# A change to a kernel

A Trainium2 kernel in raw Bass. Each change is traced through the code before it is run; then its result is given, and at the end why.

## The inputs

From the reference program:

~~~python
kernel_name = 'mk_adaln_ffn_d2_seqx_r8_c5d1bc'
~~~

The reference program's inputs, by name, type and shape:

~~~text
x: float32 [64, 32, 512]
cond_128: float32 [64, 128]
fside_S_0: float32 [32]
L0_cond_W0: float32 [128, 128]
L0_cond_b0: float32 [128]
L0_cond_W1: float32 [128, 128]
L0_cond_b1: float32 [128]
L0_cond_W2: float32 [128, 8]
L0_cond_b2: float32 [8]
L0_cond_weight: float32 [8, 32, 32, 1]
L0_cond_bias_k: float32 [8, 32]
L0_ffn_gate_w: float32 [8, 512]
L0_ffn_base_w: float32 [512, 512]
L0_ffn_base_b: float32 [512]
L0_ffn_lora_A: float32 [8, 16, 512]
L0_ffn_lora_B: float32 [8, 512, 16]
L1_cond_weight: float32 [32, 8, 9]
L1_cond_c_weight: float32 [32, 128]
L1_ffn_router_w: float32 [4, 512]
L1_ffn_A: float32 [4, 16, 512]
L1_ffn_B: float32 [4, 512, 16]
~~~

## The kernel

This version passes the check below. Parts that the changes do not touch are left out, as marked.

~~~python
from contextlib import ExitStack
import concourse.bass as bass
from concourse import mybir
F32 = mybir.dt.float32
F32R = mybir.dt.float32r
ALU = mybir.AluOpType
ACT = mybir.ActivationFunctionType
AX_X = mybir.AxisListType.X
P = 128
G = 4
TG = 4
C = 32
BT = P // C
D = 512
DC = D // P
NB = 64
TT = G * TG
TOK = TG * P
K0 = 8
# ... lines 20 to 24 left out
LG = ER0 + E0
PJ = ER1 + E1
QE, QO = 5, 4
NE, NO = QE * PJ, QO * PJ
TAPS = QE + QO
KB = 64 + K0
SCALE0 = 32.0 / 16.0
SCALE1 = 16.0 / 16.0 ** 0.5
A_COND, A_W0, A_W1, A_W2, A_B0, A_B1, A_B2, A_MB, A_N = 0, 64, 192, 320, 328, 329, 330, 338, 466
S_CTX, S_FS, S_BB, S_N = 0, 128, 129, 133
def two_layer_mixer(nc: bass.Bass, xT, early, wrep, lgw, wT, lbT, az, tapw, b1T, side, out):
    with ExitStack() as ctx:
        def sb(name, shape, dt=F32):
            return ctx.enter_context(nc.sbuf_tensor(name, shape, dt))
        def sem(name):
            return ctx.enter_context(nc.semaphore(name))
        ident = sb("ident", [P, P])
        ones = sb("ones", [P, P])
# ... lines 43 to 45 left out
        early_s = sb("early_s", [P, A_N])
        wrep_s = sb("wrep_s", [P, C, K0])
        side_s = sb("side_s", [P, S_N])
# ... lines 49 to 52 left out
        az_s = x1_flat[:, 1, 0:4 * NE].rearrange("p (m h e) -> p m h e", m=2, h=2)
# ... lines 54 to 58 left out
        zf = out_flat[:, 0:2 * TAPS * PJ].rearrange("p (a e) -> p a e", a=2)
        ZF_CHUNKS = -(-2 * TAPS * PJ // TOK)
        s_sb = sb("s_sb", [P, 2, NE])
        ue = s_sb
        late = sb("late", [P, 2 * TG * PJ + TG * ER1])
        pj_ctx = late[:, 0:TG * PJ].rearrange("p (t e) -> p t e", e=PJ)
        pj = late[:, TG * PJ:2 * TG * PJ].rearrange("p (t e) -> p t e", e=PJ)
        mw = late[:, 2 * TG * PJ:].rearrange("p (t e) -> p t e", e=ER1)
        agg = late[:, 0:TT * C].rearrange("p (t o) -> p t o", o=C)
        h1T = sb("h1T", [P, NB])
        h2T = sb("h2T", [P, NB])
        att_m = sb("att_m", [NB, 1])
        att_e = sb("att_e", [NB, K0])
        att_s = sb("att_s", [NB, 1])
        att_r = sb("att_r", [NB, 1])
        att_n = sb("att_n", [NB, K0])
        att_d = sb("att_d", [NB, TT, K0])
        tile_of = sb("tile_of", [NB, TT])
# ... lines 77 to 83 stand in the diff
        lg_sum = sb("lg_sum", [P, LG])
        pj_sum = sb("pj_sum", [P, PJ])
        row_w = sb("row_w", [P, D], F32R)
        row_b = sb("row_b", [96, TOK], F32R)
        base_h = sb("base_h", [P, DC, D], F32R)
        base_l = sb("base_l", [P, DC, D], F32R)
        lb_h = sb("lb_h", [P, D], F32R)
# ... lines 91 to 113 left out
        obc = xs_flat[0:K0, :].rearrange("k (b o) -> k b o", o=C)
        xsh = sb("xsh", [P, 2, TOK], F32R)
        xsl = sb("xsl", [P, 2, TOK], F32R)
        zh = sb("zh", [P, TG, TAPS, PJ], F32R)
        zl = sb("zl", [P, TG, TAPS, PJ], F32R)
        mwT = sb("mwT", [P, TOK], F32R)
        prods = [place[:, 0:TG * C * K0].rearrange("p (t o k) -> p t o k", t=TG, o=C)
                 for place in (p0[:, :, :].rearrange("p t d -> p (t d)"), x1_flat[:, 0, :])]
        ud = x1_flat[:, 0, 2 * TOK:2 * TOK + 2 * NO].rearrange("p (h e) -> p h e", h=2)
        def x1_parts(i):
            return (x1Th, x1Tl) if i < G - 1 else (xTh, xTl)
        def sum_parts(i):
            return (xsh, xsl) if i < G - 1 else (base_h[:, 0:2, :], base_l[:, 0:2, :])
# ... lines 127 to 132 stand in the diff
                        eq=eq[:, 0:TG * e * e].rearrange("p (t e f) -> p t e f", t=TG, f=e), rank=sb(f"rank{n}", [P, TG, e]),
                        dif=sb(f"dif{n}", [P, TG, e]), ex=sb(f"ex{n}", [P, TG, e]),
                        kept=sb(f"kept{n}", [P, TG, e]), tot=sb(f"tot{n}", [P, TG]),
                        inv=sb(f"inv{n}", [P, TG]), w=sb(f"w{n}", [P, TG, e]))
        gate0 = gate_tiles(0, E0)
        gate1 = gate_tiles(1, E1)
        ps = ctx.enter_context(nc.psum_tensor("ps", [P, 8, 512], F32))
        Y = (0, 1, 0, 1)
        DLT = (0, 1, 2, 3)
        XLG = (0, 1)
        LGM = (6, 0)
# ... lines 144 to 150 stand in the diff
            return slice(t * P, (t + 1) * P)
        def lg_cols(t):
            return slice(t % 2 * LG, (t % 2 + 1) * LG)
        consts, const_step, place_step, place_ok, warm_ok, zero_ok = (
            sem(n) for n in ("consts", "const_step", "place_step", "place_ok", "warm_ok", "zero_ok"))
        in_early, in_wrep, in_lgw, in_side, in_lb, in_az, in_tap, in_b1 = (
            sem(f"in_{n}") for n in ("early", "wrep", "lgw", "side", "lb", "az", "tap", "b1"))
        in_base = [sem(f"in_base{c}") for c in range(DC)]
        xT_in = [[sem(f"xT_in{a}{c}") for c in range(DC)] for a in range(2)]
# ... lines 160 to 167 stand in the diff
                             "tap_hi", "tap_lo", "b1_hi", "b1_lo"))
        lgsum_mm, lgsum_ok, bsum_mm, bsum_hi, bsum_lo, ctx_mm, ctx_ok, pjsum_mm, pjsum_ok, pj_ctx_ok = (
            sem(n) for n in ("lgsum_mm", "lgsum_ok", "bsum_mm", "bsum_hi", "bsum_lo", "ctx_mm", "ctx_ok",
                             "pjsum_mm", "pjsum_ok", "pj_ctx_ok"))
        x_hi, x_lo, xl_mm, xl_ok, p0_mm, p0_ok, lg_mm, lg_ok = (
            sem(n) for n in ("x_hi", "x_lo", "xl_mm", "xl_ok", "p0_mm", "p0_ok", "lg_mm", "lg_ok"))
        gate0_step, dif0_ok, ex0_ok, lw_ok, lwT_mm, lwT_hi, lwT_lo = (
            sem(n) for n in ("gate0_step", "dif0_ok", "ex0_ok", "lw_ok", "lwT_mm", "lwT_hi", "lwT_lo"))
        y_mm, x1_ok, x1_hi, x1_lo, xs_ok, xs_hi, xs_lo = (
            sem(n) for n in ("y_mm", "x1_ok", "x1_hi", "x1_lo", "xs_ok", "xs_hi", "xs_lo"))
        s_mm, u_mm, v_mm, s_ok, ze_ok, zo_ok, ze_hi, zo_hi, ze_lo, zo_lo, z_last = (
            sem(n) for n in ("s_mm", "u_mm", "v_mm", "s_ok", "ze_ok", "zo_ok", "ze_hi", "zo_hi", "ze_lo", "zo_lo", "z_last"))
# ... lines 180 to 185 stand in the diff
                return ps[rows, MWT, 0:TG // 2 * P].rearrange("p (q n) -> p q n", n=P)
            return mwT[rows, :].rearrange("p (q a n) -> p q a n", a=2, n=P)[:, :, a, :]
        def x1_part(i, n):
            hi, lo = x1_parts(i)
            if i < G - 1:
                return x1T[:, i % 2, :, cols(n)], hi[:, :, cols(n)], lo[:, :, cols(n)]
            return x1T[:, i % 2, n, :], hi[:, n, :], lo[:, n, :]
# ... lines 193 to 197 left out
            return x1T[:, i % 2, 2 * n, :], x1T[:, i % 2, 2 * n + 1, :], xs_last[:, n, :], hi[:, n, :], lo[:, n, :]
        block = ctx.enter_context(nc.Block())
        @block.sync
        def _(sp):
            def load_xT(g, c):
                sp.dma_start(xT_s[:, g % 2, c, :], xT[g, :, c, :]).then_inc(xT_in[g % 2][c], 16)
            sp.dma_start(early_s[:, :], early).then_inc(in_early, 16)
# ... lines 205 to 217 stand in the diff
                if g + 2 < G:
                    for c in range(DC):
                        sp.wait_ge(x1_ok, DC * g + c + 1)
                        load_xT(g + 2, c)
                if g:
                    for c in range(DC):
                        sp.wait_ge(out_ok, DC * (g - 1) + c + 1)
                        sp.dma_start(out[g - 1, :, c, :], outb[:, c, :]).then_inc(out_done[c], 16)
            for c in range(DC):
                sp.wait_ge(out_ok, DC * (G - 1) + c + 1)
                sp.dma_start(out[G - 1, :, c, :], outb[:, c, :]).then_inc(out_done[c], 16)
            for c in range(DC):
                sp.wait_ge(out_done[c], 16 * G)
        @block.gpsimd
        def _(pool):
            nc.gpsimd.memset(warm[:, :], 0.0).then_inc(warm_ok, 1)
            nc.gpsimd.memset(ident[:, :], 0.0).then_inc(const_step, 1)
            nc.gpsimd.memset(ones_r[:, :].bitcast(F32), 1.0).then_inc(consts, 1)
            pool.wait_ge(const_step, 1)
            nc.gpsimd.affine_select(out=ident[:, :], in_=ident[:, :], compare_op=ALU.not_equal, fill=1.0,
                                    base=0, pattern=[[-1, P]], channel_multiplier=1).then_inc(consts, 1)
            nc.gpsimd.memset(ones[:, :], 1.0).then_inc(consts, 1)
# ... lines 240 to 245 left out
            def bias_rows(g):
                if g == 1:
                    pool.wait_ge(obc_hi, 2)
                    pool.wait_ge(obc_lo, 1)
                elif g:
                    pool.wait_ge(xs_lo, TG * g)
                b0 = g * TG * BT
                nc.gpsimd.tensor_tensor(obc, attT[:, b0:b0 + TG * BT].unsqueeze(2).to_broadcast([K0, TG * BT, C]),
                                        early_s[0:K0, A_MB:A_MB + C].unsqueeze(1).to_broadcast([K0, TG * BT, C]),
                                        ALU.mult).then_inc(obc_ok, 1)
            def context(g):
                nc.gpsimd.tensor_tensor(pj_ctx[:, :, :], pj_sum[:, :].unsqueeze(1).to_broadcast([P, TG, PJ]),
                                        ctxbias[:, TG * g:TG * (g + 1)].unsqueeze(2).to_broadcast([P, TG, PJ]),
# ... lines 259 to 278 left out
                nc.gpsimd.tensor_tensor(lo, full, hi.bitcast(F32), ALU.subtract).then_inc(suv_lo, 1)
            pool.wait_ge(in_early, 16)
            pool.wait_ge(attT_ok, 1)
            bias_rows(0)
            pool.wait_ge(in_az, 16)
            nc.gpsimd.tensor_tensor(ue[:, :, :], az_s[:, 0, :, :], az_s[:, 1, :, :], ALU.subtract).then_inc(dif_ok, 1)
            pool.wait_ge(base_lo, DC)
# ... lines 286 to 292 stand in the diff
            shifted_low(3, vw_l[:, :, :], ud, vw_h[:, :, :])
            bias_rows(1)
            for c in range(DC):
                x_low(1, c)
            pool.wait_ge(tap_hi, 1)
            nc.gpsimd.tensor_tensor(tap_l[:, :, :].rearrange("p k c -> p (k c)"), tapw_s,
                                    tap_h[:, :, :].bitcast(F32).rearrange("p k c -> p (k c)"),
# ... lines 300 to 302 left out
            pool.wait_ge(lw_ok, 2)
            for t in range(TG):
                x1_low(0, t)
            pool.wait_ge(ctx_ok, 1)
            pool.wait_ge(pjsum_ok, 1)
            pool.wait_ge(mix_ok, BT * G)
# ... lines 309 to 328 left out
        def _(act):
            act.dma_start(wrep_s[:, :, :], wrep).then_inc(in_wrep, 16)
            act.wait_ge(warm_ok, 1)
            nc.scalar.activation(warm[:, :], warm[:, :], ACT.Gelu)
            def x_high(g, c):
# ... lines 334 to 336 left out
                nc.scalar.activation(xTh[:, c, :], xT_s[:, g % 2, c, :], ACT.Copy).then_inc(x_hi, 1)
            def xl_out(g, half):
                act.wait_ge(xl_mm, 2 * g + half + 1)
                if g and half == 0:
                    act.wait_ge(lw_ok, g)
                nc.scalar.activation(lgs[:, 2 * half:2 * half + 2, :].rearrange("p t e -> p (t e)"),
                                     ps[:, XLG[half], 0:2 * LG], ACT.Copy).then_inc(xl_ok, 1)
            def p0_out(g, t):
                act.wait_ge(p0_mm, TG * g + t + 1)
                if g == 0 and t == 0:
                    act.wait_ge(agg_ok, 1)
                nc.scalar.activation(p0[:, t, :], ps[:, P0[t], :], ACT.Copy).then_inc(p0_ok, 1)
            def s_out(p, t):
# ... lines 350 to 352 left out
                nc.scalar.activation(s_sb[:, t % 2, :], ps[:, ring(t, "S"), 0:NE], ACT.Copy).then_inc(s_ok, 1)
            def z_high(p, t):
# ... lines 355 to 357 left out
                nc.scalar.activation(zh[:, t, 0:QE, :].rearrange("p k e -> p (k e)"), zf[:, t % 2, 0:NE],
                                     ACT.Copy).then_inc(ze_hi, 1)
                act.wait_ge(zo_ok, TG * p + t + 1)
                nc.scalar.activation(zh[:, t, QE:TAPS, :].rearrange("p k e -> p (k e)"), zf[:, t % 2, NE:NE + NO],
                                     ACT.Copy).then_inc(zo_hi, 1)
            def gate_exp(i, g, dif_ok, ex_ok):
                act.wait_ge(dif_ok, i + 1)
                nc.scalar.activation(g["ex"][:, :, :], g["dif"][:, :, :], ACT.Exp).then_inc(ex_ok, 1)
            def lwT_high(i):
                act.wait_ge(lwT_mm, i + 1)
                nc.scalar.activation(lwTh[:, :], ps[:, LWT, :], ACT.Copy).then_inc(lwT_hi, 1)
            def x1_high(i, n):
# ... lines 370 to 377 left out
                nc.scalar.activation(hi, full, ACT.Copy).then_inc(x1_hi, 1)
            def sums_high(i, n):
                act.wait_ge(xs_ok, TG * i + n + 1)
                even, odd, full, hi, lo = sum_part(i, n)
                nc.scalar.activation(hi, full, ACT.Copy).then_inc(xs_hi, 1)
            def mwT_high(p):
                act.wait_ge(mwT_mm, p + 1)
                for a in range(2):
                    nc.scalar.activation(mw_half(mwT, 0, a), mw_half(ps, a, a), ACT.Copy).then_inc(mwT_hi, 1)
            def bias_high(g):
                act.wait_ge(obc_ok, g + 1)
                if g:
                    act.wait_ge(y_mm, DC * g)
# ... lines 391 to 397 stand in the diff
                                         ACT.Copy).then_inc(mix_ok, 1)
            def base_high(c):
                act.wait_ge(in_base[c], 16)
                nc.scalar.activation(base_h[:, c, :], wT_s[:, c, :], ACT.Copy).then_inc(base_hi, 1)
            act.wait_ge(in_early, 16)
            act.wait_ge(h1_mm, 1)
            nc.scalar.activation(h1T[:, :], ps[:, HID, 0:NB], ACT.Gelu,
                                 bias=early_s[:, A_B0:A_B0 + 1]).then_inc(h1_ok, 1)
            act.wait_ge(h2_mm, 1)
            nc.scalar.activation(h2T[:, :], ps[:, HID, 0:NB], ACT.Gelu,
                                 bias=early_s[:, A_B1:A_B1 + 1]).then_inc(h2_ok, 1)
            act.wait_ge(att_max, 1)
            nc.scalar.activation(att_e[:, :], ps[0:NB, ATT, 0:K0], ACT.Exp, bias=att_m[:, :],
                                 accum_out=att_s[:, :]).then_inc(att_exp, 1)
# ... lines 412 to 418 stand in the diff
            act.wait_ge(lgsum_mm, 1)
# ... lines 420 to 428 stand in the diff
            act.wait_ge(zero_ok, 1)
            mix_place(0)
            act.wait_ge(in_az, 16)
            nc.scalar.activation(sw_h[:, :, :], az_s[:, 1, :, :], ACT.Copy).then_inc(suv_hi, 1)
            act.wait_ge(zero_ok, 2)
            bias_high(0)
            act.wait_ge(dif_ok, 1)
# ... lines 436 to 452 stand in the diff
            xl_out(1, 0)
            xl_out(1, 1)
            for g in range(1, G):
# ... lines 456 to 474 stand in the diff
                    x_high(n, c)
                for t in range(TG):
                    s_out(p, t)
                    z_high(p, t)
                    x1_high(i, t)
                sums_high(i, 0)
                sums_high(i, 1)
                xl_out(n, 0)
                sums_high(i, 2)
                xl_out(n, 1)
                sums_high(i, 3)
                gate_exp(p, gate1, dif1_ok, ex1_ok)
                p0_out(n, 0)
                mwT_high(p)
                p0_out(n, 1)
                bias_high(n)
                gate_exp(n, gate0, dif0_ok, ex0_ok)
                p0_out(n, 2)
                lwT_high(n)
                p0_out(n, 3)
# ... lines 495 to 497 left out
            sums_high(i, 0)
# ... lines 499 to 501 left out
            sums_high(i, 1)
# ... lines 503 to 510 left out
            gate_exp(p - 1, gate1, dif1_ok, ex1_ok)
# ... lines 512 to 517 left out
            gate_exp(p, gate1, dif1_ok, ex1_ok)
            mwT_high(p)
        @block.vector
        def _(dve):
            GATE_STEPS = 7
            def gates(i, g, logits, e, scale, step_sem, dif_ok, ex_ok):
                count = [GATE_STEPS * i]
                def step(ins):
# ... lines 526 to 528 left out
                per_f = logits.unsqueeze(2).to_broadcast([P, TG, e, e])
                per_e = logits.unsqueeze(3).to_broadcast([P, TG, e, e])
                above = g["above"]
                nc.vector.reduce_max(g["top"][:, :], logits, AX_X)
                nc.vector.tensor_tensor(g["eq"][:, :, :, :], per_f, per_e, ALU.is_equal)
                step(nc.vector.tensor_tensor(above[:, :, :, 0, :], per_f, per_e, ALU.is_gt))
                nc.vector.tensor_tensor(g["dif"][:, :, :], logits,
                                        g["top"][:, :].unsqueeze(2).to_broadcast([P, TG, e]),
                                        ALU.subtract).then_inc(dif_ok, 1)
                low = lower[:, 0:e, 0:e].unsqueeze(1).to_broadcast([P, TG, e, e])
                step(nc.vector.tensor_tensor(above[:, :, :, 1, :], g["eq"][:, :, :, :], low, ALU.mult))
                step(nc.vector.reduce_sum(g["rank"][:, :, :], above[:, :, :, :, :].rearrange("p t e a f -> p t e (a f)"), AX_X))
                dve.wait_ge(ex_ok, i + 1)
                step(nc.vector.scalar_tensor_tensor(out=g["kept"][:, :, :], in0=g["rank"][:, :, :], scalar=2.0,
                                                    in1=g["ex"][:, :, :], op0=ALU.is_lt, op1=ALU.mult))
                step(nc.vector.reduce_sum(g["tot"][:, :], g["kept"][:, :, :], AX_X))
                step(nc.vector.reciprocal(g["inv"][:, :], g["tot"][:, :]))
                step(nc.vector.scalar_tensor_tensor(out=g["w"][:, :, :], in0=g["kept"][:, :, :], scalar=scale,
                                                    in1=g["inv"][:, :].unsqueeze(2).to_broadcast([P, TG, e]),
                                                    op0=ALU.mult, op1=ALU.mult))
# ... lines 549 to 563 stand in the diff
                    dve.wait_ge(lgsum_ok, 1)
                    dve.wait_ge(mixb_ok, 1)
                nc.vector.scalar_tensor_tensor(out=lgs[:, t, :], in0=lg_sum[:, :], scalar=mixbias[:, TG * i + t:TG * i + t + 1],
                                               in1=ps[:, LGM[t // 2], lg_cols(t)], op0=ALU.mult, op1=ALU.add).then_inc(lg_ok, 1)
            def route0(i):
                dve.wait_ge(lg_ok, TG * (i + 1))
                gates(i, gate0, lgs[:, :, ER0:LG], E0, SCALE0, gate0_step, dif0_ok, ex0_ok)
                if i:
                    dve.wait_ge(lwT_mm, i)
                nc.vector.tensor_tensor(lw[:, :, :].rearrange("p t (e r) -> p t e r", r=R),
                                        lgs[:, :, 0:ER0].rearrange("p t (e r) -> p t e r", r=R),
                                        gate0["w"][:, :, :].unsqueeze(3).to_broadcast([P, TG, E0, R]),
                                        ALU.mult).then_inc(lw_ok, 1)
            def lwT_low(i):
                dve.wait_ge(lwT_hi, i + 1)
                minus(lwTl[:, :], ps[:, LWT, :], lwTh[:, :]).then_inc(lwT_lo, 1)
            def bias_low(g):
                dve.wait_ge(obc_hi, 2 * (g + 1))
                minus(row_b[32:32 + K0, :], xs_flat[0:K0, :], row_b[0:K0, :]).then_inc(obc_lo, 1)
            def make_x1(i, c):
                dve.wait_ge(y_mm, DC * i + c + 1)
                dve.wait_ge(xT_in[i % 2][c], 16 * (i // 2 + 1))
                nc.vector.scalar_tensor_tensor(out=x1T[:, i % 2, c, :], in0=ps[:, Y[c], :],
                                               scalar=side_s[:, S_BB + c:S_BB + c + 1], in1=xT_s[:, i % 2, c, :],
                                               op0=ALU.add, op1=ALU.add).then_inc(x1_ok, 1)
            def z_full(p, t):
# ... lines 590 to 597 left out
                nc.vector.tensor_tensor(zf[:, t % 2, 0:NE], ps[:, ring(t, "U"), 0:NE], s_sb[:, t % 2, :],
                                        ALU.add).then_inc(ze_ok, 1)
                dve.wait_ge(v_mm, TG * p + t + 1)
                nc.vector.tensor_tensor(zf[:, t % 2, NE:NE + NO], ps[:, ring(t, "V"), 0:NO], s_sb[:, t % 2, 0:NO],
                                        ALU.add).then_inc(zo_ok, 1)
            def route1(p):
                dve.wait_ge(pj_mm, p + 1)
                dve.wait_ge(pj_ctx_ok, p + 1)
                nc.vector.tensor_tensor(pj[:, :, :], ps[:, PJB, 0:TG * PJ].rearrange("p (t e) -> p t e", e=PJ),
                                        pj_ctx[:, :, :], ALU.add).then_inc(pj_ok, 1)
                dve.wait_ge(pj_ok, p + 1)
                gates(p, gate1, pj[:, :, ER1:PJ], E1, SCALE1, gate1_step, dif1_ok, ex1_ok)
                if p:
                    dve.wait_ge(mwT_mm, p)
                nc.vector.tensor_tensor(mw[:, :, :].rearrange("p t (e r) -> p t e r", r=R),
                                        pj[:, :, 0:ER1].rearrange("p t (e r) -> p t e r", r=R),
                                        gate1["w"][:, :, :].unsqueeze(3).to_broadcast([P, TG, E1, R]),
# ... lines 615 to 619 left out
            def make_out(p, c):
# ... lines 621 to 623 left out
                nc.vector.tensor_tensor(outb[:, c, :], ps[:, DLT[c], :], x1T[:, p % 2, c, :], ALU.add).then_inc(out_ok, 1)
            def sums(i, n):
                if i < G - 1:
# ... lines 627 to 629 left out
                    if n == 0:
                        dve.wait_ge(obc_lo, max(i, 1) + 1)
# ... lines 632 to 634 left out
                nc.vector.tensor_tensor(full, even, odd, ALU.add).then_inc(xs_ok, 1)
# ... lines 636 to 642 left out
            def base_low(c):
                dve.wait_ge(base_hi, c + 1)
                minus(base_l[:, c, :], wT_s[:, c, :], base_h[:, c, :]).then_inc(base_lo, 1)
            dve.wait_ge(consts, 2)
            by_tile = ident[0:NB, 0:NB].rearrange("b (t j) -> b t j", j=BT)
            nc.vector.reduce_sum(tile_of[:, :], by_tile, AX_X).then_inc(place_step, 1)
            nc.vector.reduce_sum(place[:, :], by_tile.rearrange("b t j -> b j t"), AX_X).then_inc(place_step, 1)
            dve.wait_ge(place_step, 2)
            nc.vector.tensor_copy(place_r[:, :, :], place[:, :].unsqueeze(2).to_broadcast([NB, BT, C])).then_inc(place_ok, 1)
            dve.wait_ge(att_mm, 1)
            nc.vector.reduce_max(att_m[:, :], ps[0:NB, ATT, 0:K0], AX_X, negate=True).then_inc(att_max, 1)
            dve.wait_ge(att_exp, 1)
            nc.vector.reciprocal(att_r[:, :], att_s[:, :]).then_inc(att_inv, 1)
            dve.wait_ge(att_inv, 1)
            nc.vector.tensor_scalar(att_n[:, :], att_e[:, :], att_r[:, 0:1], None, ALU.mult).then_inc(att_ok, 1)
            nc.vector.scalar_tensor_tensor(out=att_d[:, :, :], in0=att_e[:, :].unsqueeze(1).to_broadcast([NB, TT, K0]),
                                           scalar=att_r[:, 0:1], in1=tile_of[:, :].unsqueeze(2).to_broadcast([NB, TT, K0]),
                                           op0=ALU.mult, op1=ALU.mult).then_inc(att_ok, 1)
            for c in range(DC):
                x_low(c)
# ... lines 663 to 679 stand in the diff
            route0(0)
# ... lines 681 to 705 stand in the diff
            route0(1)
            sums(0, 0)
            sums(0, 1)
            sums_low(0, 0)
# ... lines 710 to 718 stand in the diff
                    make_x1(i, c)
                if i == 1:
                    dve.wait_ge(tap_lo, 1)
                    dve.wait_ge(b1_lo, 1)
                for t in range(TG):
                    z_full(p, t)
                sums(i, 0)
# ... lines 726 to 740 left out
                lwT_low(n)
# ... lines 742 to 744 left out
            make_x1(i, 0)
            make_x1(i, 1)
            sums(i, 0)
            make_x1(i, 2)
            make_x1(i, 3)
# ... lines 750 to 779 left out
        def _(pe):
            def keep_busy(bank, n):
                for _ in range(n):
                    nc.tensor.matmul(ps[:, bank, 0:2 * P], ones_r[:, :], ones_r[:, :].unsqueeze(1).to_broadcast([P, 2, P]),
                                     start=True, stop=True)
            def hi_lo(dst, stationary, moving, start=True, stop=True):
                n = len(stationary)
                for c in range(n):
# ... lines 788 to 790 left out
                    last = nc.tensor.matmul(dst, sl, mh, start=False, stop=stop and c == n - 1)
                return last
            def mixer(i, t):
                return mixT[:, TG * i + t, :, :].rearrange("p j o -> p (j o)")
            def x_logits(g, half, tiles=(0, 1)):
                if g == 0:
                    pe.wait_ge(in_lgw, 16)
                elif g == 1:
                    if half == 0:
# ... lines 800 to 802 left out
                else:
                    pe.wait_ge(x1_ok, DC * (g - 1) + 3 + half)
                for t in (2 * half + a for a in tiles):
                    for c in range(DC):
                        pe.wait_ge(xT_in[g % 2][c], 16 * (g // 2 + 1))
                        last = nc.tensor.matmul(ps[:, XLG[half], lg_cols(t)], xT_s[:, g % 2, c, cols(t)], lgw_s[:, c, :],
                                                start=c == 0, stop=c == DC - 1)
                if tiles[-1]:
                    last.then_inc(xl_mm, 1)
            def mix_logits(i, t):
                pe.wait_ge(xl_ok, 2 * i + t // 2 + 1)
                if i < 2:
# ... lines 815 to 823 stand in the diff
                nc.tensor.matmul(ps[:, LGM[t // 2], lg_cols(t)], mixer(i, t), lgs[:, t, :],
                                 start=True, stop=True).then_inc(lg_mm, 1)
            def x_base(g, t, chunks=range(DC)):
                for c in chunks:
                    pe.wait_ge(x_lo, DC * g + c + 1)
                    if g == 0:
                        pe.wait_ge(base_lo, c + 1)
                    if g == 1 and c == 0:
                        pe.wait_ge(p0_ok, t + 1)
                    elif g > 1 and c == 0:
                        if t == 0:
                            pe.wait_ge(ze_ok, TG * (g - 1))
                            pe.wait_ge(zo_ok, TG * (g - 1))
                    last = hi_lo(ps[:, P0[t], :], [(xTh[:, c, cols(t)], xTl[:, c, cols(t)])],
                                 [(base_h[:, c, :], base_l[:, c, :])], start=c == 0, stop=c == DC - 1)
                if chunks[-1] == DC - 1:
                    last.then_inc(p0_mm, 1)
            def turn_lw(i):
                pe.wait_ge(lw_ok, i + 1)
                for t in range(TG):
                    last = nc.tensor.transpose(ps[:, LWT, cols(t)], lw[:, t, :], ident[:, :])
                last.then_inc(lwT_mm, 1)
            def mix_base(i, c):
                if c >= 2:
                    pe.wait_ge(x1_ok, DC * i + c - 1)
                elif i < 2:
                    pe.wait_ge(lg_ok, TG * (i + 1))
                    pe.wait_ge(x1_ok if i else xl_ok, 4)
                else:
                    pe.wait_ge(out_ok, DC * (i - 2) + c + 1)
# ... lines 854 to 861 stand in the diff
                    nc.tensor.matmul(ps[:, Y[c], cols(t)], p0[:, t, cols(c)], mixer(i, t), start=False, stop=False)
            def experts0(i, c):
                if c == 0:
                    pe.wait_ge(lwT_lo, i + 1)
                    if i == 0:
                        pe.wait_ge(lb_lo, 1)
                hi_lo(ps[:, Y[c], :], [(lb_h[:, cols(c)], lb_l[:, cols(c)])], [(lwTh[:, :], lwTl[:, :])],
# ... lines 869 to 873 left out
            def project(p, t):
# ... lines 875 to 885 left out
                elif t == 2:
                    pe.wait_ge(zo_ok, TG * p + 1)
                elif t == 3:
# ... lines 889 to 893 left out
                elif t:
# ... lines 895 to 897 left out
                if t == 0 and p == G - 1:
                    pe.wait_ge(ze_ok, TG * p)
                elif t:
                    pe.wait_ge(ze_ok, TG * p + t)
                hi_lo(ps[:, ring(t, "V"), 0:NO],
                      [(x1_h[:, 2 * h + 1, cols(t)], x1_l[:, 2 * h + 1, cols(t)]) for h in range(2)],
                      [(vw_h[:, h, :], vw_l[:, h, :]) for h in range(2)]).then_inc(v_mm, 1)
            def taps(p):
                if p == 0:
                    pe.wait_ge(pjsum_ok, 1)
                else:
                    pe.wait_ge(mwT_lo, 2 * p)
                for ready, odd, ks in ((ze_lo, False, range(QE)), (zo_lo, True, range(QE, TAPS))):
                    if p == G - 1:
                        pe.wait_ge(ready, TG * G - 1)
                        pe.wait_ge(z_last, 2 if odd else 1)
                    else:
                        pe.wait_ge(ready, TG * (p + 1))
                    last = hi_lo(ps[:, PJB, 0:TG * PJ], [(tap_h[:, k, :], tap_l[:, k, :]) for k in ks],
                                 [(zh[:, :, k, :], zl[:, :, k, :]) for k in ks], start=not odd, stop=odd)
                last.then_inc(pj_mm, 1)
            def turn_mw(p):
                pe.wait_ge(mw_ok, p + 1)
                for q in range(TG // 2):
                    last = nc.tensor.transpose(ps[:, MWT, q * P:(q + 1) * P],
                                               mw[:, 2 * q:2 * q + 2, :].rearrange("p a e -> p (a e)"), ident[:, :])
                last.then_inc(mwT_mm, 1)
            def experts1(p, c):
                if c == 0:
                    pe.wait_ge(mwT_lo, 2 * (p + 1))
                if p < G - 2:
                    if c == 0:
                        pe.wait_ge(lg_ok, TG * (p + 3))
                    elif c == 1:
# ... lines 932 to 934 left out
                elif p == G - 2:
                    if c == 0:
                        pe.wait_ge(x1_ok, DC * G)
                    elif c == 2:
                        pe.wait_ge(zo_ok, TG * G - 1)
                    elif c == 3:
# ... lines 941 to 948 left out
            nc.tensor.matmul(ps[:, HID, 0:NB], early_s[:, A_W0:A_W0 + P], early_s[:, A_COND:A_COND + NB],
# ... lines 950 to 952 left out
            nc.tensor.matmul(ps[:, HID, 0:NB], early_s[:, A_W1:A_W1 + P], h1T[:, :], start=True, stop=True).then_inc(h2_mm, 1)
            pe.wait_ge(consts, 3)
            nc.tensor.matmul(ps[0:NB, ATT, 0:K0], ones[0:1, 0:NB], early_s[0:1, A_B2:A_B2 + K0], start=True, stop=False)
            keep_busy(4, 4)
            pe.wait_ge(h2_ok, 1)
            nc.tensor.matmul(ps[0:NB, ATT, 0:K0], h2T[:, :], early_s[:, A_W2:A_W2 + K0], start=False, stop=True).then_inc(att_mm, 1)
            pe.wait_ge(in_lgw, 16)
            for c in range(DC):
                last = nc.tensor.matmul(ps[:, LGS, 0:LG], ones[:, :], lgw_s[:, c, :], start=c == 0, stop=c == DC - 1)
            last.then_inc(lgsum_mm, 1)
# ... lines 963 to 1007 stand in the diff
                mix_logits(1, t)
            x_base(1, 0)
            x_base(1, 1)
            x_base(1, 2)
            x_base(1, 3, (0, 1))
            turn_lw(1)
            x_base(1, 3, (2, 3))
            for i in range(1, G - 1):
# ... lines 1016 to 1024 left out
                x_base(n, 0)
                x_base(n, 1, (0, 1))
                turn_mw(p)
                x_base(n, 1, (2, 3))
                x_base(n, 2)
                for c in range(DC):
                    experts1(p, c)
                x_base(n, 3, (0, 1))
                turn_lw(n)
                x_base(n, 3, (2, 3))
# ... lines 1035 to 1054 left out
def kernel(**inputs):
# ... lines 1056 to 1066 left out
    early[:, A_COND:A_COND + NB] = a["cond_128"].T
    early[:, A_W0:A_W0 + P] = a["L0_cond_W0"]
    early[:, A_W1:A_W1 + P] = a["L0_cond_W1"]
    early[:, A_W2:A_W2 + K0] = a["L0_cond_W2"]
    early[:, A_B0] = a["L0_cond_b0"]
    early[:, A_B1] = a["L0_cond_b1"]
    early[0, A_B2:A_B2 + K0] = a["L0_cond_b2"]
    early[0:K0, A_MB:A_MB + P] = _np.tile(a["L0_cond_bias_k"], (1, BT))
    side = _np.zeros((P, S_N), _np.float32)
    side[:, S_CTX:S_CTX + P] = _np.tile(a["L1_cond_c_weight"].T, (1, BT))
    side[:, S_FS] = _np.tile(a["fside_S_0"], BT)
    side[:, S_BB:S_BB + DC] = by_chunk(a["L0_ffn_base_b"]).reshape(DC, P).T
    wrep = _np.tile(a["L0_cond_weight"][..., 0].transpose(2, 1, 0), (BT, 1, 1))
# ... lines 1080 to 1084 left out
    rows = _np.concatenate([a["L1_ffn_A"].reshape(ER1, D), a["L1_ffn_router_w"]], 0).T
    padded = _np.zeros((D + 16, PJ), _np.float32)
    padded[4:4 + D] = rows
    az = _np.zeros((P, 2, 2, QE, PJ), _np.float32)
    for m in range(2):
        for h in range(2):
            for q in range(QE):
                first = 2 * (P * h + q) + m
                az[:, m, h, q] = padded[first:first + 2 * P:2]
    tapw = _np.zeros((BT, C, TAPS, BT, C), _np.float32)
    conv = a["L1_cond_weight"]
    CI = conv.shape[1]
    for n in range(TAPS):
        k = 2 * n if n < QE else 2 * (n - QE) + 1
        for g in range(C // CI):
            own = slice(g * CI, (g + 1) * CI)
            for j in range(BT):
# ... lines 1102 to 1104 left out
    for name, v in (("xT", xT), ("early", early), ("wrep", wrep), ("lgw", lgw), ("wT", wT), ("lbT", lbT),
                    ("az", az.reshape(P, 2, 2, NE)), ("tapw", tapw.reshape(P, TAPS * P)), ("b1T", b1T), ("side", side)):
# ... lines 1107 to 1113 left out
    return o.transpose(0, 4, 2, 1, 3).reshape(NB, C, D)
~~~

## The check

Each version is built for the chip and then run in the instruction-level simulator with its race detector on. The run must end, and the outputs must be finite and agree with the reference within bounds. A version can fail by a data race, a semaphore race, a deadlock, NaN or inf, wrong values, a read of memory that it has not written, or a refusal by the build. The simulator fills memory that was never written with NaN and refuses most reads of bytes that still belong to an earlier tile. The race detector takes semaphore waits and drains, with what follows from them, as order. Queue order serves between TensorE's matmuls and transposes, except in the row-tile case below; on another engine it does not order a compute instruction's write after an earlier compute instruction's read, whatever the distance. It also counts as data races, when nothing orders them, two engines on one PSUM bank and 32-partition quadrant, reads included; two matmuls from different row tiles of one tiling mode into one bank and quadrant; and two Pool instructions in which different Q7 cores both read or both write the same 16 partitions, the cores being counted from each operand's start partition. A wait on an engine's compute instruction covers its earlier compute instructions. Most reads of SBUF or PSUM bytes last written under another tensor's name are refused, padding included.

## Change 1, to the kernel above

~~~diff
--- before.py
+++ after.py
@@ -77,7 +77,6 @@
         place = sb("place", [NB, BT])
         place_r = sb("place_r", [NB, BT, C])
         attT = sb("attT", [K0, NB])
-        attb_s = sb("attb_s", [P, TT, K0])
         mixT = sb("mixT", [P, TT, BT, C])
         mixbias = sb("mixbias", [P, TT])
         ctxbias = sb("ctxbias", [P, TT])
@@ -127,6 +126,7 @@
         xs_last = xT_s[:, 0, 0:2, :]
         above = sb("above", [P, TG * E0 * 2 * E0])
         eq = sb("eq", [P, TG * E0 * E0])
+        prod_half = above[:, 0:TG // 2 * C * K0].rearrange("p (t o k) -> p t o k", t=TG // 2, o=C)
         def gate_tiles(n, e):
             return dict(top=sb(f"top{n}", [P, TG]),
                         above=above[:, 0:TG * e * 2 * e].rearrange("p (t e s f) -> p t e s f", t=TG, s=2, f=e),
@@ -144,7 +144,12 @@
         P0 = (2, 3, 4, 5)
         LWT, PJB, MWT = 6, 7, 7
         RING = (2, 3, 4, 5)
-        HID, ATT, ATTT, ATTB, MXB, LGS, BSUM, CTXB, PSUMB = 7, 6, 7, 6, 7, 5, 7, 7, 7
+        HID, ATT, LGS, BSUM = 7, 6, 5, 1
+        attT_b = ps[0:K0, 6, 0:NB]
+        mixb_b = ps[:, 6, 0:NB]
+        ctx_b = ps[:, 6, NB:2 * NB]
+        attb_b = ps[:, 7, 0:TT * K0]
+        psum_b = ps[:, 7, 0:PJ]
         def ring(t, k):
             return RING[(3 * t + "SUV".index(k)) % len(RING)]
         def cols(t):
@@ -160,8 +165,8 @@
         out_done = [sem(f"out_done{c}") for c in range(DC)]
         h1_mm, h1_ok, h2_mm, h2_ok, att_mm, att_max, att_exp, att_inv, att_ok = (
             sem(n) for n in ("h1_mm", "h1_ok", "h2_mm", "h2_ok", "att_mm", "att_max", "att_exp", "att_inv", "att_ok"))
-        attb_mm, attb_ok, attT_mm, attT_ok, prod_ok, agg_ok, mix_ok, mixb_mm, mixb_ok, obc_ok, obc_hi, obc_lo = (
-            sem(n) for n in ("attb_mm", "attb_ok", "attT_mm", "attT_ok", "prod_ok", "agg_ok", "mix_ok",
+        attb_mm, attT_mm, attT_ok, prod_ok, agg_ok, mix_ok, mixb_mm, mixb_ok, obc_ok, obc_hi, obc_lo = (
+            sem(n) for n in ("attb_mm", "attT_mm", "attT_ok", "prod_ok", "agg_ok", "mix_ok",
                              "mixb_mm", "mixb_ok", "obc_ok", "obc_hi", "obc_lo"))
         base_hi, base_lo, lb_hi, lb_lo, dif_ok, suv_hi, suv_lo, tap_hi, tap_lo, b1_hi, b1_lo = (
             sem(n) for n in ("base_hi", "base_lo", "lb_hi", "lb_lo", "dif_ok", "suv_hi", "suv_lo",
@@ -180,6 +185,8 @@
         pj_mm, pj_ok, gate1_step, dif1_ok, ex1_ok, mw_ok, mwT_mm, mwT_hi, mwT_lo, d_mm, out_ok = (
             sem(n) for n in ("pj_mm", "pj_ok", "gate1_step", "dif1_ok", "ex1_ok", "mw_ok",
                              "mwT_mm", "mwT_hi", "mwT_lo", "d_mm", "out_ok"))
+        MIX_STEPS = (1, 2, 4, 6)
+        attb = attb_b.rearrange("p (t k) -> p t k", k=K0)
         def mw_half(where, half, a):
             rows = slice(half * ER1, (half + 1) * ER1)
             if where is ps:
@@ -205,13 +212,13 @@
             sp.dma_start(lgw_s[:, :, :], lgw).then_inc(in_lgw, 16)
             for c in range(DC):
                 load_xT(0, c)
+            sp.dma_start(side_s[:, :], side).then_inc(in_side, 16)
             for c in range(DC):
                 sp.dma_start(wT_s[:, c, :], wT[:, c, :]).then_inc(in_base[c], 16)
-            sp.dma_start(side_s[:, :], side).then_inc(in_side, 16)
+            sp.dma_start(az_s, az).then_inc(in_az, 16)
             sp.dma_start(lbT_s, lbT).then_inc(in_lb, 16)
             for c in range(DC):
                 load_xT(1, c)
-            sp.dma_start(az_s, az).then_inc(in_az, 16)
             sp.dma_start(tapw_s, tapw).then_inc(in_tap, 16)
             sp.dma_start(b1T_s, b1T).then_inc(in_b1, 16)
             for g in range(G):
@@ -286,7 +293,7 @@
             pool.wait_ge(base_hi, DC)
             nc.gpsimd.tensor_tensor(ud, az_s[:, 0, :, PJ:NE], az_s[:, 1, :, 0:NO], ALU.subtract).then_inc(dif_ok, 1)
             shifted_low(1, sw_l[:, :, :], az_s[:, 1, :, :], sw_h[:, :, :])
-            pool.wait_ge(lw_ok, 1)
+            pool.wait_ge(lb_lo, 1)
             pool.wait_ge(dif_ok, 1)
             shifted_low(2, uw_l[:, :, :], ue[:, :, :], uw_h[:, :, :])
             pool.wait_ge(dif_ok, 2)
@@ -391,7 +398,7 @@
                 for r in (0, 64):
                     nc.scalar.activation(row_b[r:r + K0, :], xs_flat[0:K0, :], ACT.Copy).then_inc(obc_hi, 1)
             def mix_place(g):
-                act.wait_ge(agg_ok, g + 1)
+                act.wait_ge(agg_ok, MIX_STEPS[g])
                 for j in range(BT):
                     rows = slice(j * C, (j + 1) * C)
                     nc.scalar.activation(mixT[rows, TG * g:TG * (g + 1), j, :], agg[rows, TG * g:TG * (g + 1), :],
@@ -412,7 +419,7 @@
             x_high(0, 0)
             x_high(0, 1)
             act.wait_ge(attT_mm, 1)
-            nc.scalar.activation(attT[:, :], ps[0:K0, ATTT, 0:NB], ACT.Copy).then_inc(attT_ok, 1)
+            nc.scalar.activation(attT[:, :], attT_b, ACT.Copy).then_inc(attT_ok, 1)
             x_high(0, 2)
             x_high(0, 3)
             base_high(0)
@@ -420,9 +427,6 @@
             nc.scalar.activation(lg_sum[:, :], ps[:, LGS, 0:LG], ACT.Copy).then_inc(lgsum_ok, 1)
             base_high(1)
             xl_out(0, 0)
-            act.wait_ge(attb_mm, 1)
-            nc.scalar.activation(attb_s[:, :, :].rearrange("p t k -> p (t k)"), ps[:, ATTB, 0:TT * K0],
-                                 ACT.Copy).then_inc(attb_ok, 1)
             base_high(2)
             base_high(3)
             xl_out(0, 1)
@@ -436,17 +440,17 @@
             nc.scalar.activation(uw_h[:, :, :], ue[:, :, :], ACT.Copy).then_inc(suv_hi, 1)
             act.wait_ge(in_lb, 16)
             nc.scalar.activation(lb_h[:, :], lbT_s, ACT.Copy).then_inc(lb_hi, 1)
-            gate_exp(0, gate0, dif0_ok, ex0_ok)
             act.wait_ge(dif_ok, 2)
             nc.scalar.activation(vw_h[:, :, :], ud, ACT.Copy).then_inc(suv_hi, 1)
+            gate_exp(0, gate0, dif0_ok, ex0_ok)
+            act.wait_ge(bsum_mm, 1)
+            nc.scalar.activation(row_w[:, :], ps[:, BSUM, :], ACT.Copy).then_inc(bsum_hi, 1)
             act.wait_ge(in_tap, 16)
             nc.scalar.activation(tap_h[:, :, :].rearrange("p k c -> p (k c)"), tapw_s, ACT.Copy).then_inc(tap_hi, 1)
             act.wait_ge(in_b1, 16)
             nc.scalar.activation(b1_h[:, :], b1T_s, ACT.Copy).then_inc(b1_hi, 1)
             for t in range(TG):
                 p0_out(0, t)
-            act.wait_ge(bsum_mm, 1)
-            nc.scalar.activation(row_w[:, :], ps[:, BSUM, :], ACT.Copy).then_inc(bsum_hi, 1)
             lwT_high(0)
             for c in range(DC):
                 x_high(1, c)
@@ -456,19 +460,19 @@
                 mix_place(g)
             bias_high(1)
             act.wait_ge(pjsum_mm, 1)
-            nc.scalar.activation(pj_sum[:, :], ps[:, PSUMB, 0:PJ], ACT.Copy).then_inc(pjsum_ok, 1)
+            nc.scalar.activation(pj_sum[:, :], psum_b, ACT.Copy).then_inc(pjsum_ok, 1)
             for t in range(TG):
                 x1_high(0, t)
             gate_exp(1, gate0, dif0_ok, ex0_ok)
             p0_out(1, 0)
+            p0_out(1, 1)
             sums_high(0, 0)
             sums_high(0, 1)
-            p0_out(1, 1)
-            sums_high(0, 2)
-            sums_high(0, 3)
             p0_out(1, 2)
             lwT_high(1)
             p0_out(1, 3)
+            sums_high(0, 2)
+            sums_high(0, 3)
             for i in range(1, G - 1):
                 p, n = i - 1, i + 1
                 for c in range(DC):
@@ -549,15 +553,16 @@
                 assert count[0] == GATE_STEPS * (i + 1)
             def minus(lo, full, hi):
                 return nc.vector.tensor_tensor(lo, full, hi.bitcast(F32), ALU.subtract)
-            def mix_sum(g, attb):
-                prod = prods[min(g, 1)]
-                if g == 1:
-                    dve.wait_ge(base_lo, DC)
-                nc.vector.tensor_tensor(prod, attb[:, TG * g:TG * (g + 1), :].unsqueeze(2).to_broadcast([P, TG, C, K0]),
-                                        wrep_s[:, :, :].unsqueeze(1).to_broadcast([P, TG, C, K0]),
+            def mix_sum(step, prod, t0, n):
+                nc.vector.tensor_tensor(prod, attb[:, t0:t0 + n, :].unsqueeze(2).to_broadcast([P, n, C, K0]),
+                                        wrep_s[:, :, :].unsqueeze(1).to_broadcast([P, n, C, K0]),
                                         ALU.mult).then_inc(prod_ok, 1)
-                dve.wait_ge(prod_ok, g + 1)
-                nc.vector.reduce_sum(agg[:, TG * g:TG * (g + 1), :], prod, AX_X).then_inc(agg_ok, 1)
+                dve.wait_ge(prod_ok, step)
+                nc.vector.reduce_sum(agg[:, t0:t0 + n, :], prod, AX_X).then_inc(agg_ok, 1)
+            def mix_half(g, half):
+                step = MIX_STEPS[g - 1] + half + 1
+                dve.wait_ge(agg_ok, step - 1)
+                mix_sum(step, prod_half, TG * g + half * TG // 2, TG // 2)
             def logits(i, t):
                 dve.wait_ge(lg_mm, TG * i + 2 * (t // 2) + 2)
                 if i == 0:
@@ -663,17 +668,22 @@
             base_low(0)
             dve.wait_ge(attb_mm, 1)
             dve.wait_ge(in_wrep, 16)
-            attb = ps[:, ATTB, 0:TT * K0].rearrange("p (t k) -> p t k", k=K0)
-            dve.wait_ge(attb_ok, 1)
-            mix_sum(0, attb)
+            mix_sum(1, prods[0], 0, TG)
             base_low(1)
             base_low(2)
             base_low(3)
             dve.wait_ge(mixb_mm, 1)
+            dve.wait_ge(ctx_mm, 1)
             for j in range(BT):
                 rows = slice(j * C, (j + 1) * C)
-                last = nc.vector.tensor_copy(mixbias[rows, :], ps[rows, MXB, j:NB:BT])
+                last = nc.vector.tensor_copy(mixbias[rows, :], mixb_b[rows, j:NB:BT])
             last.then_inc(mixb_ok, 1)
+            dve.wait_ge(in_side, 16)
+            for j in range(BT):
+                rows = slice(j * C, (j + 1) * C)
+                last = nc.vector.tensor_scalar(ctxbias[rows, :], ctx_b[rows, j:NB:BT],
+                                               side_s[rows, S_FS:S_FS + 1], None, ALU.add)
+            last.then_inc(ctx_ok, 1)
             for t in range(TG):
                 logits(0, t)
             dve.wait_ge(consts, 4)
@@ -681,25 +691,21 @@
             bias_low(0)
             dve.wait_ge(lb_hi, 1)
             minus(lb_l[:, :], lbT_s, lb_h[:, :]).then_inc(lb_lo, 1)
-            dve.wait_ge(agg_ok, 1)
-            mix_sum(1, attb_s)
             dve.wait_ge(bsum_hi, 1)
             minus(row_w[64:96, :], ps[64:96, BSUM, :], row_w[64:96, :]).then_inc(bsum_lo, 1)
             lwT_low(0)
-            for g in (2, 3):
-                dve.wait_ge(agg_ok, g)
-                mix_sum(g, attb_s)
-            dve.wait_ge(ctx_mm, 1)
-            dve.wait_ge(in_side, 16)
-            for j in range(BT):
-                rows = slice(j * C, (j + 1) * C)
-                last = nc.vector.tensor_scalar(ctxbias[rows, :], ps[rows, CTXB, j:NB:BT],
-                                               side_s[rows, S_FS:S_FS + 1], None, ALU.add)
-            last.then_inc(ctx_ok, 1)
-            dve.wait_ge(agg_ok, G)
+            dve.wait_ge(base_lo, DC)
+            mix_sum(2, prods[1], TG, TG)
+            mix_half(2, 0)
+            mix_half(2, 1)
             dve.wait_ge(suv_lo, 3)
-            for c in range(DC):
-                make_x1(0, c)
+            make_x1(0, 0)
+            mix_half(3, 0)
+            make_x1(0, 1)
+            mix_half(3, 1)
+            make_x1(0, 2)
+            make_x1(0, 3)
+            dve.wait_ge(agg_ok, MIX_STEPS[G - 1])
             bias_low(1)
             for t in range(TG):
                 logits(1, t)
@@ -710,9 +716,9 @@
             sums(0, 2)
             sums_low(0, 1)
             sums(0, 3)
+            lwT_low(1)
             sums_low(0, 2)
             sums_low(0, 3)
-            lwT_low(1)
             for i in range(1, G - 1):
                 p, n = i - 1, i + 1
                 for c in range(DC):
@@ -815,9 +821,7 @@
                     pe.wait_ge(mix_ok, BT * (i + 1))
                 else:
                     pe.wait_ge(mix_ok, BT * G)
-                if i == 0:
-                    pe.wait_ge(attb_ok, 1)
-                elif t == 0:
+                if i and t == 0:
                     pe.wait_ge(lwT_lo, i)
                 elif i == 1 and t == 2:
                     pe.wait_ge(x1_ok, DC - 1)
@@ -854,8 +858,6 @@
                 if c == 0:
                     pe.wait_ge(obc_hi, 2 * (i + 1))
                     pe.wait_ge(obc_lo, i + 1)
-                    if i == 0:
-                        pe.wait_ge(bsum_lo, 1)
                 nc.tensor.matmul(ps[:, Y[c], :], row_w[0:KB, cols(c)], row_b[0:KB, :], start=True, stop=False)
                 for t in range(TG):
                     pe.wait_ge(p0_ok, TG * i + t + 1)
@@ -963,45 +965,46 @@
             keep_busy(4, 2)
             x_logits(0, 0, (0,))
             pe.wait_ge(att_ok, 1)
-            nc.tensor.transpose(ps[0:K0, ATTT, 0:NB], att_n[:, :], ident[0:NB, 0:NB]).then_inc(attT_mm, 1)
+            nc.tensor.transpose(attT_b, att_n[:, :], ident[0:NB, 0:NB]).then_inc(attT_mm, 1)
             pe.wait_ge(place_ok, 1)
             pe.wait_ge(att_ok, 2)
-            nc.tensor.matmul(ps[:, ATTB, 0:TT * K0], place_r[:, :, :].rearrange("b j c -> b (j c)"),
+            nc.tensor.matmul(attb_b, place_r[:, :, :].rearrange("b j c -> b (j c)"),
                              att_d[:, :, :].rearrange("b t k -> b (t k)"), start=True, stop=True).then_inc(attb_mm, 1)
             x_logits(0, 0, (1,))
             x_logits(0, 1)
             pe.wait_ge(attT_ok, 1)
-            nc.tensor.matmul(ps[:, MXB, 0:NB], early_s[0:K0, A_MB:A_MB + P], attT[:, :], start=True, stop=True).then_inc(mixb_mm, 1)
+            nc.tensor.matmul(mixb_b, early_s[0:K0, A_MB:A_MB + P], attT[:, :], start=True, stop=True).then_inc(mixb_mm, 1)
+            pe.wait_ge(in_side, 16)
+            nc.tensor.matmul(ctx_b, side_s[:, S_CTX:S_CTX + P], early_s[:, A_COND:A_COND + NB],
+                             start=True, stop=True).then_inc(ctx_mm, 1)
             pe.wait_ge(lgsum_ok, 1)
             for t in range(TG):
                 x_base(0, t, (0,))
             for t in range(TG):
                 x_base(0, t, (1,))
-            pe.wait_ge(prod_ok, 1)
+            pe.wait_ge(mixb_ok, 1)
+            pe.wait_ge(ctx_ok, 1)
             for t in range(TG):
                 mix_logits(0, t)
-            for c in range(2, DC):
-                for t in range(TG):
-                    x_base(0, t, (c,))
-            pe.wait_ge(mixb_ok, 1)
+            pe.wait_ge(base_lo, DC)
             for n, part in enumerate((base_h, base_l)):
                 for c in range(DC):
                     last = nc.tensor.matmul(ps[:, BSUM, :], ones_r[:, :], part[:, c, :],
                                             start=n + c == 0, stop=n == 1 and c == DC - 1)
             last.then_inc(bsum_mm, 1)
+            for c in range(2, DC):
+                for t in range(TG):
+                    x_base(0, t, (c,))
             turn_lw(0)
             x_logits(1, 0)
+            pe.wait_ge(bsum_lo, 1)
             x_logits(1, 1)
-            pe.wait_ge(bsum_lo, 1)
-            pe.wait_ge(in_side, 16)
-            nc.tensor.matmul(ps[:, CTXB, 0:NB], side_s[:, S_CTX:S_CTX + P], early_s[:, A_COND:A_COND + NB],
-                             start=True, stop=True).then_inc(ctx_mm, 1)
             make_y(0)
-            pe.wait_ge(ctx_ok, 1)
             pe.wait_ge(in_az, 16)
+            pe.wait_ge(prod_ok, MIX_STEPS[G - 1])
             for m in range(2):
                 for h in range(2):
-                    last = nc.tensor.matmul(ps[:, PSUMB, 0:PJ], ones[:, :], az_s[:, m, h, 2 * PJ:3 * PJ],
+                    last = nc.tensor.matmul(psum_b, ones[:, :], az_s[:, m, h, 2 * PJ:3 * PJ],
                                             start=m + h == 0, stop=m + h == 2)
             last.then_inc(pjsum_mm, 1)
             for t in range(TG):
~~~

### Trace

1. The hunks in order.
- `attb_s` is removed. `prod_half` is added as a view of `above[:, 0:512]`.
- Banks move: attT, mixb and ctx to bank 6, attb and psum to bank 7, BSUM to bank 1.
- `attb_ok` is removed. `MIX_STEPS = (1, 2, 4, 6)` and `attb` over bank 7 are added.
- SP issues side and az earlier. Pool waits `lb_lo` instead of `lw_ok`.
- ACT: `mix_place` waits `MIX_STEPS[g]`, the attb copy goes, and vw_h, gate_exp, bsum, p0_out and sums_high are reordered.
- DVE: `mix_sum` is rewritten, `mix_half` added, ctxbias moved early, halves interleaved with `make_x1(0, c)`, `lwT_low(1)` moved up.
- PE: ctx, BSUM and several waits move.

2. Bank 6 from the start. ATT is read by DVE (`att_max`) and ACT (`att_exp`). DVE waits `att_exp` before `att_ok`, and PE waits `att_ok` 1 before the transpose into `attT_b`. ACT reads that and raises `attT_ok`, which PE awaits before `mixb_b`. The ctx matmul follows on PE into columns 64 to 127. Could DVE read mixb while ctx is being written? No: DVE waits `mixb_mm` and `ctx_mm` before the first copy. Per the Trainium skill's PSUM page, `start=True` clears only bits, not data, so columns 0 to 63 survive; neither group accumulates further.

3. The next bank 6 write is `mix_logits(0, 0)`. PE now waits `mixb_ok` 1 and `ctx_ok` 1, both raised by the last DVE reader of each. The removed `attb_ok` and `prod_ok` 1 waits guarded attb in bank 6, which is no longer there. `turn_lw(0)` follows `lw_ok` 1, after DVE's `lg_ok` reads. `mix_logits(1, 0)` still waits `lwT_lo` 1.

4. Bank 7. HID is read by ACT, and PE has waited `h2_ok` before writing `attb_b`. DVE now reads it six times, the last time at step 6. What else writes bank 7 meanwhile? BSUM, MXB and CTXB have all left it; the next printed write is `psum_b`, after `pe.wait_ge(prod_ok, MIX_STEPS[G - 1])`, that is 6. The sixth product's increment comes on completion of its PSUM read. ACT reads psum after `pjsum_mm`, and `taps(0)` waits `pjsum_ok`.

5. Bank 1. `xl_out(0, 1)` reads it, and PE waits `xl_ok` 2 in `mix_logits(0, 2)`, before BSUM. Then ACT reads (`bsum_hi`), DVE reads rows 64 to 95 after `bsum_hi` (`bsum_lo`), and PE waits `bsum_lo` 1 before `x_logits(1, 1)` writes bank 1. `make_y(0)` comes later, so the wait deleted from `mix_base` is covered for `row_w` too. `Y[1]` is guarded by `xl_ok` 4. BSUM reads all of base_h and base_l: `base_lo` DC is awaited, and DVE had waited `base_hi`.

6. Step numbers by hand.
- `mix_sum(1, prods[0], 0, 4)`: prod 1, agg 1.
- `mix_sum(2, prods[1], 4, 4)`: prod 2, agg 2.
- `mix_half(2, 0)`: step 2+0+1=3, waits agg 2, tiles 8 and 9. `mix_half(2, 1)`: step 4, tiles 10 and 11.
- `mix_half(3, 0)`: 4+0+1=5, tiles 12 and 13. `mix_half(3, 1)`: 6, tiles 14 and 15.

ACT waits 1, 2, 4, 6 for groups 0 to 3, which matches. All 16 tiles are produced once.

7. Reuse of scratch. `prods[1]` is x1_flat[:, 0, 0:1024] (4*32*8). The base staging readers are finished by `dve.wait_ge(base_lo, DC)`, as before. `ud` begins at 1024, so there is no overlap. `make_x1(0, 0)` writes floats 0 to 511: is the reduce of step 2 ordered before it? `mix_half(2, 0)` waits `agg_ok` 2, so yes. `make_x1(0, 2)` overwrites `ud`; `suv_lo` 3 is awaited before `make_x1(0, 0)`, covering both ACT's and Pool's reads.

8. `prod_half` lies in `above`. The rank reduce of `gates(0)` reads it. Its order before `mix_half(2, 0)` comes through `lwT_low(0)`: DVE waits `lwT_hi` 1, which follows `lwT_mm` 1 and PE's `lw_ok` 1, a later DVE instruction than the reduce. Half against half: each waits `agg_ok` step-1. Against `gates(1)`: `dve.wait_ge(agg_ok, 6)` stands before. Size: 512 floats against 8*E0*E0, which needs E0 of at least 8. E0's line is left out; `lw` turned whole to 128 rows fits E0 of 8, likely by the input `L0_ffn_lora_A` [8, 16, 512]. It is the same tensor name, fully written before the reduce reads it.

9. `prods[0]` in p0 is now used once. ACT's first `p0_out` waits `agg_ok` 1, raised by its reader. `agg` shares bytes with `pj_ctx`; Pool waits `mix_ok` BT*G before `context`, so the later halves remain safe.

10. Pool's `lb_lo` 1 in place of `lw_ok` 1: DVE raises `lb_lo` after `route0(0)`, so it covers the old wait. Does it close a cycle? `lb_lo` needs ACT's `lb_h`, which precedes vw_h. vw_h needs `dif_ok` 2, which Pool issues before that wait, after `base_lo` DC. No cycle. vw_h no longer follows `dif0_ok`. Its storage is in left-out lines; its input `ud` is ordered by `dif_ok` 2.

11. Deadlock around `make_y(0)`. It needs `xl_ok` 4, `p0_ok`, `lwT_lo`, `obc_lo`, and `x1_ok` 1 and 2 for c of 2 and 3. ACT issues gate_exp, bsum, tap, b1, p0_out, lwT_high, x_high, then `xl_out(1, 1)`, all before `mix_place(1)`. The bsum wait is served because PE puts BSUM right after `mix_logits(0)`. DVE reaches `make_x1(0, 0)` with `suv_lo` 3, whose Pool inputs need only `lb_lo` and vw_h. Step 5 of the sums follows `y_mm` 1, step 6 follows `y_mm` 2, and neither is asked for by `make_y(0)`. PE asks for prod 6 only afterwards. `bias_high(1)` waits `y_mm` 4, reachable since `x1_ok` 2 precedes `mix_half(3, 1)`.

12. The second reorder. ACT `p0_out(1, 1)` before `sums_high(0, 0)` needs `x_base(1, 1)`, whose printed waits are `x_lo` and `p0_ok`, not the sums. DVE `lwT_low(1)` before `sums_low(0, 2)` waits `lwT_hi` 2; ACT reaches that after `p0_out(1, 2)` and `turn_lw(1)`, which need `lw_ok` 2 alone. `sums_high(0, 2)` then finds `xs_ok` 3 from a sum issued before `lwT_low(1)`. The waits at the head of `sums` are left out.

13. az, side and lb have separate semaphores, and each consumer still waits its own: PE and DVE wait `in_side`, ACT, Pool and PE wait `in_az`. az goes into x1_flat[:, 1], which `make_x1(1, c)` overwrites only after later PE work that follows pjsum.

14. Operand legality. The products take one PSUM input and one SBUF input on VectorE, which may take one tensor from PSUM. The ctxbias operands all start at partition 32j. `j:NB:BT` of a 64-column view gives 16 columns, matching [32, 16]. Pool gains no PSUM operand. SBUF shrinks by 512 bytes per partition.

15. Weighing. No printed line leaves a conflict open. The riskiest new access is DVE's long life in bank 7 through `attb`, closed by PE's wait on `prod_ok` 6; next is `prod_half` over `above`, closed by `lwT_hi` 1 and the `agg_ok` chain. What remains is the hidden placement of vw_h and the head of `sums`. The forecast is a pass.

Verdict before the run: it passes the check (chance of passing: 83 in 100).

### Result

The version passed the check. It also gave the right result on a Trainium2 chip.

## Why change 1 passed

A near version failed with a data race:

~~~text
PsumBankConflict: PSUM bank conflict (core 0): Activation READ(ps) and the earlier PE WRITE(ps) both use PSUM bank 7, partitions 0-31, and nothing orders them: the earlier instruction is PE instruction #36 and engine Activation is only synchronized with PE instructions through #35.
Prior Instruction I-1334 :  PE Matmult wait:S[att_ok]>=2 out=[dt.float32@ps_set+3712:[[4096, 128], [1, 128]]] in=[dt.float32@att_d_set:[[128, 64], [1, 128]], dt.float32@place_r_set:[[128, 64], [1, 128]]] start_tensor_calc=True stop_tensor_calc=True tile_size=(64, 128) tile_position=(0, 0)  update:S[attb_mm]++1
[cut]
~~~

From that version to this one (the hunks that bear on the fault; 8 others are left out):

~~~diff
--- before.py
+++ after.py
@@ -146,9 +146,9 @@
         RING = (2, 3, 4, 5)
         HID, ATT, LGS, BSUM = 7, 6, 5, 1
-        attT_b = ps[0:K0, 7, 0:NB]
-        mixb_b = ps[:, 7, 0:NB]
-        ctx_b = ps[:, 7, NB:2 * NB]
-        attb_b = ps[:, 7, 2 * NB:2 * NB + TT * K0]
-        psum_b = ps[:, 7, 2 * NB + TT * K0:2 * NB + TT * K0 + PJ]
+        attT_b = ps[0:K0, 6, 0:NB]
+        mixb_b = ps[:, 6, 0:NB]
+        ctx_b = ps[:, 6, NB:2 * NB]
+        attb_b = ps[:, 7, 0:TT * K0]
+        psum_b = ps[:, 7, 0:PJ]
         def ring(t, k):
             return RING[(3 * t + "SUV".index(k)) % len(RING)]
~~~

The easiest break is the short stretch on PE where the transpose into `attT_b` is followed by the matmul into `attb_b`. Between them PE waits only `place_ok` and `att_ok` 2, not `attT_ok`, while ACT may still be reading `attT_b` on partitions 0 to 7. What keeps this right is the placement `attT_b = ps[0:K0, 6, 0:NB]` against `attb_b = ps[:, 7, 0:TT * K0]`: two banks. The next bank 6 write, `mixb_b`, comes after `pe.wait_ge(attT_ok, 1)`.

The near version put both in bank 7. Its message names the PE matmul waiting `att_ok` 2, output at 3712 = 7*512 + 2*NB, which is its `attb_b`, against an ACT read of bank 7, partitions 0-31. The read is not printed; it is likely the `attT` copy, which waits `attT_mm`, so PE #35 is likely the transpose. Disjoint columns do not help: the Trainium skill's PSUM page counts conflicts by bank and 32-partition quadrant, and the message applies that rule.

The old kernel also had them apart, `ATTT` 7 and `ATTB` 6. Later bank 7 reads of `attb` by DVE are closed by `pe.wait_ge(prod_ok, MIX_STEPS[G - 1])`, value 6, before `psum_b`. Both `mixb_ok` and `ctx_ok` precede the bank 6 logits.

The trace in hindsight. Steps 2 to 4 decided it, though none notes that the `attb_b` matmul has no `attT_ok` wait and is safe only because `attT_b` lies in another bank.

Step 1 is false in "attb and psum to bank 7": `PSUMB` was already 7, so only attb moved there. Step 9's "now used once" is true but nothing new: `prods[min(g, 1)]` already used `prods[0]` only for g = 0. Step 12 overstates in "need `lw_ok` 2 alone": `p0_out(1, 2)` needs `x_base(1, 2)`, with its `x_lo` and `p0_ok` waits, and on ACT `lwT_high(1)` also comes after `sums_high(0, 1)`, whose sum DVE issues before `lwT_low(1)`.

Steps 6, 7 and 14 recount correctly: steps 3 to 6, 1024 floats, 512 bytes. Step 8 guessed E0 from left-out lines; step 12 left the head of `sums` open, and step 10 the storage of vw_h. The pass shows no race or wrong value from these in the simulator, and the chip result was right.

To carry over. When small PSUM results are moved between banks, list for each pair of TensorE writes, adjacent or not, the other engine's reader of the first, and check that the second write is in another bank or quadrant or waits for that reader, or that the reader waits for both writes, as DVE does for `mixb_b` and `ctx_b`; separate columns in one bank and quadrant do not suffice.
